# A change to a kernel

A Trainium2 kernel in raw Bass. Each change is traced through the code before it is run; then its result is given, and at the end why.

## The inputs

From the reference program:

~~~python
kernel_name = 'mk_early_fusion_d1_tok_img1024_r4_e8c935'
~~~

The reference program's inputs, by name, type and shape:

~~~text
x: float32 [32, 3, 64, 64]
txt: float32 [32, 32, 256]
L0_tok_ln1_w: float32 [768]
L0_tok_W: float32 [256, 768]
L0_tok_ln2_w: float32 [256]
L0_attn_Wq: float32 [256, 256]
L0_attn_bq: float32 [256]
L0_attn_Wk: float32 [256, 256]
L0_attn_bk: float32 [256]
L0_attn_Wv: float32 [256, 256]
L0_attn_bv: float32 [256]
L0_attn_Wo: float32 [256, 256]
L0_attn_bo: float32 [256]
L0_attn_Wks: float32 [256]
L0_attn_bks: float32 []
L0_ffn_shared_w1: float32 [256, 1024]
L0_ffn_shared_b1: float32 [1024]
L0_ffn_shared_w2: float32 [1024, 256]
L0_ffn_shared_b2: float32 [256]
L0_ffn_router_w: float32 [256, 8]
L0_ffn_router_b: float32 [8]
L0_ffn_exp_w1: float32 [8, 256, 1024]
L0_ffn_exp_b1: float32 [8, 1024]
L0_ffn_exp_w2: float32 [8, 1024, 256]
L0_ffn_exp_b2: float32 [8, 256]
~~~

## The kernel

This version passes the check below. Parts that the changes do not touch are left out, as marked.

~~~python
from contextlib import ExitStack
import numpy as np
import concourse.bass as bass
from concourse import mybir
F32 = mybir.dt.float32
BF16 = mybir.dt.bfloat16
F32R = mybir.dt.float32r
I32 = mybir.dt.int32
U32 = mybir.dt.uint32
ALU = mybir.AluOpType
ACT = mybir.ActivationFunctionType
AX = mybir.AxisListType
P = 128
IMAGES, CHANNELS, SIDE, PATCH = 32, 3, 64, 16
GRID = SIDE // PATCH
IMG_TOK = GRID * GRID
TXT_TOK = 32
SEQ = IMG_TOK + TXT_TOK
D = 256
KD = D // P
PD = CHANNELS * PATCH * PATCH
KP = PD // P
HEADS, HS = 16, 16
# ... lines 24 to 28 left out
TOKENS = IMAGES * SEQ
TILES = TOKENS // P
ROUNDS = 4
# ... lines 32 to 38 stand in the diff
SORTED = FIRST + SLOT_TILES
ORDERS = EXPERTS + 2
RING = 2
W1_AT, W2_AT = 0, KD * FF
SPLIT = W2_AT + KF * D
PIECE = 1024
KPAD = 64
def reach(engine, sem, n):
    if not isinstance(n, int) or n > 0:
        engine.wait_ge(sem, n)
class Chain:
    def __init__(self, engine, sem):
        self.engine, self.sem, self.n, self.base = engine, sem, 0, 0
    def ends(self, ins):
        ins.then_inc(self.sem, 1)
        self.n += 1
    def settled(self):
        self.engine.wait_ge(self.sem, self.base + self.n)
# ... lines 57 to 61 left out
def program(nc, a, out):
    ctx = ExitStack()
    with ctx:
        def sb(name, shape, dt=F32):
            return ctx.enter_context(nc.sbuf_tensor(name, shape, dt))
# ... lines 67 to 70 left out
        own = dram("own", [TOKENS, D])
        rows = dram("rows", [SLOT_TILES * P, D])
# ... lines 73 to 79 stand in the diff
        ones = sb("ones", [P, P], BF16)
        numbers = sb("numbers", [P, 64])
        vcols = sb("vcols", [P, 12])
        ln2_w = sb("ln2_w", [P, D])
        bo = sb("bo", [P, D])
        rb = sb("rb", [P, EXPERTS])
        rw = sb("rw", [P, KD, EXPERTS])
        w_t = sb("w_t", [P, 4, KD, D])
        h = sb("h", [P, TILES, D])
        xf = sb("xf", [P, TILES, D])
        ring = sb("ring", [P, RING, 2 * SPLIT], F32R)
        b1s = sb("b1s", [P, RING, FF])
# ... lines 92 to 103 stand in the diff
        bn = sb("bn", [P, 8, 6])
        mv = sb("mv", [P, 4, 2])
        ve = sb("ve", [P, 4])
        rstd = sb("rstd", [P, 4])
# ... lines 108 to 124 left out
        end = sb("end", [P, EXPERTS])
# ... lines 126 to 134 left out
        free_i = sb("free_i", [1, 2, EXPERTS], I32)
        with ExitStack() as early:
# ... lines 137 to 154 stand in the diff
        h_lo = sb("h_lo", [P, KF, P], F32R)
        x_hi = sb("x_hi", [P, KD, P], F32R)
        x_lo = sb("x_lo", [P, KD, P], F32R)
        y = sb("y", [P, D])
        spare_hidden = [sb("h_hi_spare", [P, KF, P], F32R), sb("h_lo_spare", [P, KF, P], F32R)]
        yr = raw[:, 0:YR_BUFS * TOP * D].rearrange("p (b c d) -> p b c d", b=YR_BUFS, c=TOP)
        sm_tri = xf_t[:, 0, 0, :]
        S = {n: sem(n) for n in (
# ... lines 163 to 169 stand in the diff
            "wo_mm", "hb_ready", "h_new", "xf_ready", "xf_kept", "xf_tr", "xf_put", "rt_mm", "rt_read", "rt_lg", "rt_exp",
            "xf_stored", "rank_mm", "cnt_ready", "slots_ready", "scattered", "w1_ready", "w2_ready",
# ... lines 172 to 176 left out
        SIDE_BANK = {"T": (6, 7, 6), "W": (7, 6, 7), "Q": (6, 7), "X": (6, 7, 6), "R": (7,), "K": (6, 7), "V": (6, 7)}
        def xn_puts(i, n):
            return KD * ((R_TILES + 1) * i + (n + 1 if n else 0))
        GROUPS = ([0], [1, 2], [3, 4, 5, 6], [7, 8, 9, 10], [11])
# ... lines 181 to 192 stand in the diff
            return tuple(a[n][o - 1] for n in ("exp_w1", "exp_w2", "exp_b1", "exp_b2"))
        def tile_rows(dst, j):
            i, n = divmod(j, R_TILES)
            if n == 0:
                return dst[R_IMG * i:R_IMG * (i + 1), 0:IMG_TOK, :]
# ... lines 198 to 200 left out
        def _(sp):
            sp.dma_start(px[:, 0], a["patches"][0:P, :]).then_inc(S["px0_loaded"], 16)
            sp.dma_start(tw_t[:], a["tok_w"].rearrange("(k p) d -> p k d", p=P)).then_inc(S["tw_loaded"], 16)
            for i in range(1, ROUNDS):
                sp.dma_start(px[:, i], a["patches"][P * i:P * (i + 1), :]).then_inc(S["px_loaded"], 16)
            for n, name in enumerate(("wq", "wk", "wv", "wo")):
                sp.dma_start(w_t[:, n], a[name].rearrange("(k p) d -> p k d", p=P)).then_inc(S["w_loaded"], 16)
# ... lines 208 to 211 left out
            sp.dma_start(sm_tri, a["c_tri"]).then_inc(S["tri_loaded"], 16)
            own_v = own.rearrange("(t p) d -> p t d", p=P)
            def store_round(i):
# ... lines 215 to 220 stand in the diff
            def load(t, table, row, first=False):
                if not first:
                    sp.wait_ge(S["x_tr"], t)
                sp.dma_start(xs[:], table[bass.ds(row, 1)].rearrange("o p d -> (o p) d")).then_inc(S["xs_loaded"], 16)
# ... lines 225 to 231 stand in the diff
            store_round(ROUNDS - 2)
# ... lines 233 to 235 left out
            sp.wait_ge(S["xf_stored"], 16 * ROUNDS)
            with sp.Fori(3, FIRST) as t:
                load(t, own_t, t)
            sp.wait_ge(S["scattered"], 16 * TOP * TILES)
# ... lines 240 to 249 left out
            for n, j in enumerate(COMBINED):
                sp.wait_ge(S["combined"], n + 1)
                sp.dma_start(tile_rows(out, j), h[:, j, :]).then_inc(S["out_stored"], 16)
            sp.wait_ge(S["out_stored"], 16 * TILES)
        @block.gpsimd
        def _(pool):
            g = nc.gpsimd
            g.memset(xf_s[:, 0, :], 0.0).then_inc(S["zero_set"], 1)
            g.memset(half[:], -0.5).then_inc(S["pool_set"], 1)
            g.memset(one8[:], 1.0).then_inc(S["fill_set"], 1)
            g.memset(pr[:], 0.0).then_inc(S["pool_set"], 1)
            g.memset(xn_t[:, :, :, SEQ:], 0.0).then_inc(S["fill_set"], 1)
            g.memset(order_f[:], 0.0).then_inc(S["fill_set"], 1)
            W_DST = ((raw[:, W1_AT:W2_AT].rearrange("p (k f) -> p k f", k=KD), S["raw1_loaded"]),
                     (raw[:, W2_AT:SPLIT].rearrange("p (k d) -> p k d", k=KF), S["raw2_loaded"]))
            def load_raw(o, layer):
                dst, loaded = W_DST[layer]
                g.dma_start(dst, weights_of(o)[layer].rearrange("(k p) c -> p k c", p=P)).then_inc(loaded, 16)
            def load_bias(o, layer):
                dst, loaded = ((b1s, b1_loaded), (b2s, b2_loaded))[layer]
# ... lines 270 to 274 left out
            def high_part(dst, piece):
                g.tensor_scalar(dst(0), piece, 1.0, 0.0, ALU.mult, ALU.add).then_inc(S["w_hi"], 1)
            def low_part(dst, piece, n):
                pool.wait_ge(S["w_hi"], n + 1)
                g.tensor_tensor(dst(SPLIT), piece, dst(0).bitcast(F32), ALU.subtract).then_inc(S["w_lo"], 1)
            PIECES = SPLIT // PIECE
            def split_layer(o, layer):
                pool.wait_ge(W_DST[layer][1], 16 * (o + 1))
                for c in range(PIECES // 2 * layer, PIECES // 2 * (layer + 1)):
                    dst, piece = split_piece(o, c)
# ... lines 285 to 290 left out
            def inverse_root(n, k, ready="ve_ready", done="rstd_ready", first=0):
                pool.wait_ge(S[ready], k)
                g.tensor_tensor(rstd[:, first:n], ve[:, first:n], half[:, first:n], ALU.pow).then_inc(S[done], 1)
            def head_root(i):
# ... lines 295 to 302 stand in the diff
            for layer in range(2):
# ... lines 304 to 307 left out
            def head_bias(i):
                pool.wait_ge(S["xn_ready"], R_TILES * (i + 1))
                for n in range(R_TILES):
# ... lines 311 to 323 stand in the diff
                pool.wait_ge(S["xf_ready"], R_TILES * i + n + 1)
                g.tensor_copy(xf[:, R_TILES * i + n, :], xf_s[:, n, :]).then_inc(S["xf_kept"], 1)
            head_bias(0)
            for i in range(ROUNDS):
# ... lines 328 to 354 stand in the diff
            for layer in range(2):
                load_raw(1, layer)
            pool.wait_ge(S["zeroed"], 16)
# ... lines 358 to 389 left out
        def _(act):
            s = nc.scalar
# ... lines 392 to 401 stand in the diff
                          xf_s[:, 0, :].unsqueeze(1).broadcast_to([P, SLOT_TILES, D])).then_inc(S["zeroed"], 16)
            act.wait_ge(S["pool_set"], 2)
            s.activation(pad[0:1, 0:1], half[0:1, 0:1], ACT.Exp).then_inc(S["pad_set"], 1)
            act.wait_ge(S["fill_set"], 3)
            def xn_tile(i, n):
                act.wait_ge(S["xn_tr"], R_TILES * i + n + 1)
                src = ps[:, SIDE_BANK["T"][n], 0:KD * P].rearrange("p (k c) -> p k c", k=KD)
                for k in range(KD):
                    for g in ((0, 1), (0,), (1,))[n]:
                        toks, at_t = (IMG_TOK, 0) if n == 0 else (TXT_TOK, IMG_TOK)
                        c = 4 * toks * g if n == 0 else 0
# ... lines 413 to 418 stand in the diff
                             bias=vcols[:, 8 + k:9 + k]).then_inc(S["k_put"], 1)
            def values(i, n):
                act.wait_ge(S["v_mm"], 2 * i + n + 1)
# ... lines 422 to 435 stand in the diff
                    .then_inc(S["xf_put"], 1)
            def router_exp(i):
                act.wait_ge(S["rt_lg"], i + 1)
                s.activation(g_exp[:], g_lg[:], ACT.Exp).then_inc(S["rt_exp"], 1)
# ... lines 440 to 466 stand in the diff
                s.copy(x_hi[:].rearrange("p k c -> p (k c)"), ps[:, 5, 0:KD * P]).then_inc(S["x_high"], 1)
# ... lines 468 to 494 left out
        def _(dve):
# ... lines 496 to 502 left out
            def variance(first, last, parts):
                ch.settled()
                for i in range(first, last):
                    ch.ends(e.bn_aggr(mv[:, i, :], bn[:, parts * i:parts * (i + 1), :]))
                ch.settled()
# ... lines 508 to 514 stand in the diff
                    dve.wait_ge(S["pn_tr"], 2 * i + c + 1)
                    e.tensor_copy(pn_t[:, i, lo:hi].rearrange("p k c -> p (k c)"), ps[:, bank, 0:P * (hi - lo)])\
                        .then_inc(S["pn_put"], 1)
            def embed(first, last):
# ... lines 519 to 522 left out
                for i in range(first, last):
                    ch.ends(e.scalar_tensor_tensor(h[:, R_TILES * i, :], h[:, R_TILES * i, :], rstd[:, i:i + 1],
                                                   pos[:], ALU.mult, ALU.add))
            dve.wait_ge(S["px0_loaded"], 16)
            statistics(2, 0, pixels(0))
            variance(0, 1, 2)
# ... lines 529 to 534 stand in the diff
                    .then_inc(S["w_put"], 1)
# ... lines 536 to 543 left out
            dve.wait_ge(S["rstd_tok"], 2)
# ... lines 545 to 547 left out
            dve.wait_ge(S["c_loaded"], 16 * C_LOADS)
            dve.wait_ge(S["rstd_tok"], 3)
# ... lines 550 to 553 left out
            def spread(i, signal):
# ... lines 555 to 561 left out
                e.tensor_scalar(ve[:, 0:R_TILES], mv[:, 0:R_TILES, 1], EPS, None, ALU.add).then_inc(S[signal], 1)
            def normalise(i, dst, signal):
                for n in range(R_TILES):
                    e.tensor_scalar(dst[:, n, :], h[:, R_TILES * i + n, :], mv[:, n, 0:1], rstd[:, n:n + 1],
                                    ALU.subtract, ALU.mult).then_inc(S[signal], 1)
# ... lines 567 to 616 stand in the diff
                h_n = h[:, R_TILES * i + n, :]
                e.tensor_tensor(h_n, ps[:, SIDE_BANK["W"][n], 0:D], h_n, ALU.add).then_inc(S["h_new"], 1)
# ... lines 619 to 621 left out
            def tail_normalise(i):
                dve.wait_ge(S["zeroed"], 16)
                dve.wait_ge(S["rstd_tail"], i + 1)
                reach(dve, S["xf_kept"], R_TILES * i)
                normalise(i, xf_s, "xf_ready")
# ... lines 627 to 630 left out
            def router_logits(i):
                dve.wait_ge(S["rt_mm"], i + 1)
                e.tensor_tensor(g_lg[:], ps[:, SIDE_BANK["R"][0], 0:R_TILES * EXPERTS]
                                .rearrange("p (n e) -> p n e", e=EXPERTS),
                                rb[:].unsqueeze(1).broadcast_to(R8), ALU.add).then_inc(S["rt_read"], 1)
# ... lines 636 to 639 left out
            def choose(i):
# ... lines 641 to 655 left out
                for c in range(TOP):
                    e.tensor_tensor(pick[:, c, R_TILES * i:R_TILES * (i + 1), :],
                                    numbers[:, 43:43 + EXPERTS].unsqueeze(1).broadcast_to(R8),
                                    g_idf[:, :, c:c + 1].broadcast_to(R8), ALU.is_equal).then_inc(S["cnt_ready"], 1)
# ... lines 660 to 663 left out
            head_normalise(0)
            turned(3)
            dve.wait_ge(S["xn_tr"], R_TILES)
            for i in range(1, ROUNDS):
# ... lines 668 to 710 stand in the diff
                dve.wait_ge(S["cnt_ready"], TOP * ROUNDS)
                e.tensor_tensor(cnt[:], pick[:, 0], pick[:, 1], ALU.add).then_inc(S["cnt_ready"], 1)
# ... lines 713 to 738 left out
            def tables():
# ... lines 740 to 743 left out
                dve.wait_ge(S["fill_set"], 3)
# ... lines 745 to 765 left out
            def bias1(t, started=True):
                s_ = slot_of(t)
                for n in range(2):
# ... lines 769 to 771 left out
                    e.tensor_tensor(hp[:, 512 * n:512 * (n + 1)], ps[:, n, :],
                                    b1s[:, bass.ds(s_, 1), 512 * n:512 * (n + 1)]
                                    .rearrange("p o f -> p (o f)"), ALU.add).then_inc(S["hp_ready"], 1)
            def h_evac(t):
                for n in range(2):
                    dve.wait_ge(S["ht_hi"], 2 * t + n + 1)
                    hi, lo = hidden(t)
                    e.tensor_tensor(lo[:, 4 * n:4 * n + 4].rearrange("p k c -> p (k c)"), ps[:, 2 + n, :],
                                    hi[:, 4 * n:4 * n + 4].rearrange("p k c -> p (k c)").bitcast(F32),
                                    ALU.subtract).then_inc(S["ht_put"], 1)
            def bias2(t):
                s_ = slot_of(t)
                dve.wait_ge(S["l2"], t + 1)
                e.tensor_tensor(y[:], ps[:, 4, 0:D], b2s[:, bass.ds(s_, 1), :]
                                .rearrange("p o f -> p (o f)"), ALU.add).then_inc(S["y_ready"], 1)
# ... lines 787 to 847 left out
            def add_shared(t):
                h_j = h[:, t - SLOT_TILES, :]
                dve.wait_ge(S["l2"], t + 1)
                e.tensor_tensor(h_j, ps[:, y_bank(t), 0:D], h_j, ALU.add).then_inc(S["y_ready"], 1)
# ... lines 852 to 871 left out
        def _(pe):
            t_ = nc.tensor
            pe.wait_ge(S["c0_loaded"], 16 * 2)
            def embed(i):
# ... lines 876 to 882 stand in the diff
                    pe.wait_ge(S["w_put"], KP)
                pe.wait_ge(S["pn_put"], 2 * (i + 1))
                for k in range(KP):
                    last = t_.matmul(ps[:, 1 + i, 0:D], pn_t[:, i, k, :], tw_t[:, k, :], start=k == 0, stop=k == KP - 1)
                last.then_inc(S["tok_mm"], 1)
            def transpose_xn(i, n):
                if n == 2:
                    pe.wait_ge(S["xn_put"], xn_puts(i, 1))
                elif i:
                    pe.wait_ge(S["v_put"], 2 * i - 1 + n)
                else:
                    pe.wait_ge(S["pn_put"], 2 * (ROUNDS - 1))
                pe.wait_ge(S["xn_ready"], R_TILES * i + n + 1)
                for k in range(KD):
                    last = t_.transpose(ps[:, SIDE_BANK["T"][n], P * k:P * (k + 1)], xn[:, n, P * k:P * (k + 1)],
                                        ident[:])
                last.then_inc(S["xn_tr"], 1)
            def project(i, n):
                w, r = divmod(n, 2)
                pe.wait_ge(S["xn_put"], xn_puts(i, 3))
# ... lines 903 to 909 stand in the diff
                last.then_inc(S["proj"], 1)
            def make_values(i, n):
                if i < 2:
                    pe.wait_ge(S["k_put"], 2 * i + n + 1)
# ... lines 914 to 923 left out
            def output(i, n):
                if n == 2:
                    pe.wait_ge(S["h_new"], R_TILES * i + 1)
                elif i + 2 < ROUNDS:
                    pe.wait_ge(S["xn_put"], xn_puts(i + 2, 2 + n))
                elif i + 1 < ROUNDS:
                    pe.wait_ge(S["v_put"], 2 * (i + 1) + 2)
                elif n == 0:
                    pe.wait_ge(S["rt_read"], i)
                else:
                    pe.wait_ge(S["xf_put"], R_TILES * i)
                pe.wait_ge(S["o_put"], 8 * (i + 1))
                for k in range(KD):
                    last = t_.matmul(ps[:, SIDE_BANK["W"][n], 0:D], o_t[:, k, n, :], w_t[:, 3, k, :],
                                     start=k == 0, stop=k == KD - 1)
                last.then_inc(S["wo_mm"], 1)
            def transpose_xf(i, n):
                if i + 2 < ROUNDS and n < 2:
                    pe.wait_ge(S["k_put"], 2 * (i + 2) + n + 1)
                elif n == 2:
                    pe.wait_ge(S["xf_put"], R_TILES * i + 1)
                pe.wait_ge(S["xf_ready"], R_TILES * i + n + 1)
                for k in range(KD):
                    last = t_.transpose(ps[:, SIDE_BANK["X"][n], P * k:P * (k + 1)], xf_s[:, n, P * k:P * (k + 1)],
                                        ident[:])
                last.then_inc(S["xf_tr"], 1)
            def route(i):
                pe.wait_ge(S["xf_put"], R_TILES * (i + 1))
                for n in range(R_TILES):
                    for k in range(KD):
                        last = t_.matmul(ps[:, SIDE_BANK["R"][0], 8 * n:8 * n + 8], xf_t[:, n, k, :], rw[:, k, :],
# ... lines 955 to 1002 stand in the diff
            for n in range(R_TILES):
# ... lines 1004 to 1009 left out
            scores(0, 0)
            for i in range(ROUNDS):
                before, after = i > 0, i + 1 < ROUNDS
                for u in range(UNITS):
# ... lines 1014 to 1055 stand in the diff
                pe.wait_ge(S["tok_done"], 1)
                last = t_.matmul(ps[:, 6, 0:TILES * EXPERTS], tri[:], cnt[:].rearrange("p t e -> p (t e)"),
# ... lines 1058 to 1065 left out
            def x_transpose(t, first=False):
                pe.wait_ge(S["xs_loaded"], 16 * (t + 1))
                if first:
                    pe.wait_ge(S["o_put"], 8 * ROUNDS)
# ... lines 1070 to 1157 left out
def constants():
# ... lines 1159 to 1161 left out
    bias = np.where(k < q, f(0), np.where(k == q, times, f(-1e30))).astype(f)
    odd = ((np.arange(P) // HS) % 2).astype(f)
    parity = np.stack([1 - odd, odd, (1 - odd) * f(HS ** -0.5), odd * f(HS ** -0.5)], 1).astype(f)
# ... lines 1165 to 1173 left out
    return {"c_ident": np.eye(P, dtype=f), "c_bias": np.tile(bias, (2, 1)), "c_parity": parity, "c_numbers": numbers,
            "c_pos": np.tile(pe, (P // IMG_TOK, 1)),
# ... lines 1176 to 1200 left out
~~~

## The check

Each version is built for the chip and then run in the instruction-level simulator with its race detector on. The run must end, and the outputs must be finite and agree with the reference within bounds. A version can fail by a data race, a semaphore race, a deadlock, NaN or inf, wrong values, a read of memory that it has not written, or a refusal by the build. The simulator fills memory that was never written with NaN and refuses most reads of bytes that still belong to an earlier tile.

## Change 1, to the kernel above

~~~diff
--- before.py
+++ after.py
@@ -32,7 +32,14 @@
 R_IMG = IMAGES // ROUNDS
 R_TOK = R_IMG * SEQ
 R_TILES = R_TOK // P
-UNITS = 8
+UNITS = 4
+QUAD = 4
+THIRD = 16
+THIRDS = SEQ // THIRD
+HALF = P // HS
+WIDTHS = tuple(THIRD * (t + 1) for t in range(THIRDS))
+STARTS = tuple(QUAD * sum(WIDTHS[:t]) for t in range(THIRDS))
+ROW = QUAD * sum(WIDTHS)
 SLOT_TILES = TOP * TOKENS // P + EXPERTS - 1
 ALL_TILES = TILES + SLOT_TILES
 FIRST = 7
@@ -73,7 +80,7 @@
         ys = dram("ys", [SLOT_TILES * P, D])
         ps = ctx.enter_context(nc.psum_tensor("ps", [P, 8, 512], F32))
         ident = sb("ident", [P, P])
-        attn_bias = sb("attn_bias", [2 * SEQ, SEQ])
+        attn_bias = sb("attn_bias", [P, ROW])
         parity = sb("parity", [P, 4])
         pos = sb("pos", [P, D])
         tri = sb("tri", [P, P], BF16)
@@ -92,12 +99,12 @@
         b2s = sb("b2s", [P, RING, D])
         xn = sb("xn", [P, R_TILES, D])
         xn_t = sb("xn_t", [P, KD, R_IMG, KPAD])
-        lg = sb("lg", [2 * SEQ, 2, 8, SEQ])
-        pr = sb("pr", [2 * SEQ, 2, 8, KPAD])
-        mx = sb("mx", [2 * SEQ, 2, 8])
-        sm = sb("sm", [2 * SEQ, 2, 8])
-        rs = sb("rs", [2 * SEQ, 2, 8])
-        p_t = sb("p_t", [KPAD + SEQ, 2, 4 * 2 * SEQ])
+        qx = sb("qx", [P, KD, HALF, R_IMG, SEQ])
+        pr = sb("pr", [P, 2, THIRDS, QUAD, KPAD])
+        mx = sb("mx", [P, 2, THIRDS, QUAD])
+        sm = sb("sm", [P, 2, THIRDS, QUAD])
+        rs = sb("rs", [P, 2, THIRDS, QUAD])
+        bq4 = sb("bq4", [P, KD])
         o_t = sb("o_t", [P, KD, R_TILES, P])
         xf_s = sb("xf_s", [P, R_TILES, D])
         xf_t = sb("xf_t", [P, R_TILES, KD, P])
@@ -137,18 +144,20 @@
             def sb_early(name, shape):
                 return early.enter_context(nc.sbuf_tensor(name, shape, F32))
             px = sb_early("px", [P, ROUNDS, PD])
-            pn = sb_early("pn", [P, ROUNDS, PD])
             pn_t = sb_early("pn_t", [P, ROUNDS, KP, P])
             tw_t = sb_early("tw_t", [P, KP, D])
+            bias3 = sb_early("bias3", [P, THIRDS, SEQ])
         xs = sb("xs", [P, D])
         raw = sb("raw", [P, SPLIT])
         with ExitStack() as middle:
             def sb_middle(name, shape):
                 return middle.enter_context(nc.sbuf_tensor(name, shape, F32))
-            qx = sb_middle("qx", [P, 2, KD, R_IMG, 2, SEQ])
             k_t = sb_middle("k_t", [P, 2, KD, R_TOK])
             v = sb_middle("v", [P, 2, R_IMG // 2, D])
-            o_odd = sb_middle("o_odd", [P, KD, 4 * SEQ])
+            o_odd = sb_middle("o_odd", [P, 2, QUAD * SEQ])
+            p_t = sb_middle("p_t", [KPAD + SEQ, 2, 2, THIRDS * P])
+            q_s = sb_middle("q_s", [P, KD, R_TOK])
+            lg = sb_middle("lg", [P, 2, ROW])
         hp = sb("hp", [P, FF])
         hg = sb("hg", [P, FF])
         h_hi = sb("h_hi", [P, KF, P], F32R)
@@ -163,7 +172,7 @@
             "c0_loaded", "c_loaded", "px0_loaded", "px_loaded", "tw_loaded", "tri_loaded", "w_loaded", "txt_loaded",
             "raw1_loaded", "raw2_loaded",
             "b1_0", "b1_1", "b2_0", "b2_1", "w_hi", "w_lo", "pad_set",
-            "zeroed", "zero_set", "fill_set", "vec_step", "pool_set", "ve_tok", "rstd_tok", "ve_tail", "rstd_tail",
+            "qx_zeroed", "bias3_loaded", "bias_set", "bq4_set", "q0_spread", "q1_spread", "zeroed", "zero_set", "fill_set", "vec_step", "pool_set", "ve_tok", "rstd_tok", "ve_tail", "rstd_tail",
             "w_put", "pn_ready", "pn_tr", "pn_put", "tok_mm", "tok_done",
             "ve_ready", "rstd_ready", "xn_ready", "xn_tr", "xn_put", "proj", "q_put", "k_put", "v_mm", "v_put",
             "scores", "logits", "shifted", "expd", "recip", "probs", "pr_tr", "pt_put", "av", "o_put",
@@ -181,12 +190,15 @@
         COMBINED = sum(GROUPS, [])
         assert sorted(COMBINED) == list(range(TILES))
         assert all(j <= FIRST + b for b, group in enumerate(GROUPS) for j in group)
+        def third(buf, n, t):
+            return buf[:, n % 2, STARTS[t]:STARTS[t] + QUAD * WIDTHS[t]].rearrange("p (b k) -> p b k", b=QUAD)
         def hidden(t):
             return spare_hidden if isinstance(t, int) and t == ALL_TILES - 2 else (h_hi, h_lo)
         def y_bank(t):
             return 5 if isinstance(t, int) and t == ALL_TILES - 1 else 4
         block = ctx.enter_context(nc.Block())
-        C_LOADS = 8
+        C_LOADS = 7
+        q_spread = [S["q0_spread"], S["q1_spread"]]
         def weights_of(o):
             if o in (0, ORDERS - 1):
                 return a["shared_w1"], a["shared_w2"], a["shared_b1"], a["shared_b2"]
@@ -215,6 +227,17 @@
                 sp.wait_ge(S["xf_kept"], R_TILES * (i + 1))
                 sp.dma_start(own_v[:, R_TILES * i:R_TILES * (i + 1), :], xf[:, R_TILES * i:R_TILES * (i + 1), :])\
                     .then_inc(S["xf_stored"], 16)
+            def spread_queries(i):
+                for k in range(KD):
+                    sp.wait_ge(S["q_put"], KD * i + k + 1)
+                    if i == 0:
+                        sp.wait_ge(S["qx_zeroed"], 1)
+                    else:
+                        sp.wait_ge(S["scores"], UNITS * (i - 1) + 2 * (k + 1))
+                    for j in range(HALF):
+                        rows_j = slice(HS * j, HS * (j + 1))
+                        sp.dma_start(qx[rows_j, k, j].rearrange("p b q -> p (b q)"), q_s[rows_j, k, :])\
+                            .then_inc(q_spread[k], 16)
             ys_v = ys.rearrange("(t p) d -> t p d", p=P)
             rows_t = rows.rearrange("(t p) d -> t p d", p=P)
             own_t = own.rearrange("(t p) d -> t p d", p=P)
@@ -225,7 +248,10 @@
             def store(n):
                 sp.wait_ge(S["y_ready"], FIRST + n + 1)
                 sp.dma_start(ys_v[bass.ds(n, 1)].rearrange("o p d -> (o p) d"), y[:]).then_inc(S["y_stored"], 16)
+            for i in range(ROUNDS - 1):
+                spread_queries(i)
             store_round(0)
+            spread_queries(ROUNDS - 1)
             store_round(1)
             sp.wait_ge(S["xf_stored"], 16 * 2)
             load(0, own_t, 0, first=True)
@@ -295,8 +321,13 @@
                 inverse_root(R_TILES, 1 + i)
             pool.wait_ge(S["pool_set"], 2)
             inverse_root(1, 1, "ve_tok", "rstd_tok")
+            g.memset(qx[:], 0.0).then_inc(S["qx_zeroed"], 1)
             inverse_root(4, 2, "ve_tok", "rstd_tok", first=1)
             inverse_root(1, 3, "ve_tok", "rstd_tok")
+            pool.wait_ge(S["bias3_loaded"], 16 * HALF)
+            for t, (at, w) in enumerate(zip(STARTS, WIDTHS)):
+                g.tensor_copy(attn_bias[:, at:at + QUAD * w].rearrange("p (b k) -> p b k", k=w),
+                              bias3[:, t:t + 1, 0:w].broadcast_to([P, QUAD, w])).then_inc(S["bias_set"], 1)
             head_root(0)
             inverse_root(4, 4, "ve_tok", "rstd_tok", first=1)
             pool.wait_ge(S["tok_done"], 1)
@@ -311,13 +342,12 @@
                     h_n = h[:, R_TILES * i + n, :]
                     g.tensor_tensor(h_n, h_n, bo[:], ALU.add).then_inc(S["hb_ready"], 1)
             def multiply(n):
-                if n < 0:
-                    return
                 pool.wait_ge(S["recip"], n + 1)
-                reach(pool, S["pr_tr"], n - 1)
-                g.tensor_tensor(pr[:, n % 2, :, 0:SEQ], lg[:, n % 2],
-                                rs[:, n % 2].unsqueeze(2).broadcast_to([2 * SEQ, 8, SEQ]), ALU.mult)\
-                    .then_inc(S["probs"], 1)
+                reach(pool, S["pr_tr"], 2 * (n - 1))
+                for t, w in enumerate(WIDTHS):
+                    g.tensor_tensor(pr[:, n % 2, t, :, 0:w], third(lg, n, t),
+                                    rs[:, n % 2, t].unsqueeze(2).broadcast_to([P, QUAD, w]), ALU.mult)\
+                        .then_inc(S["probs"], 1)
             def tail_root(i):
                 inverse_root(R_TILES, i + 1, "ve_tail", "rstd_tail")
             def keep(i, n):
@@ -328,27 +358,26 @@
                 before, after = i > 0, i + 1 < ROUNDS
                 dst, piece = split_piece(0, i)
                 for u in range(UNITS):
-                    multiply(UNITS * i + u - 1)
+                    multiply(UNITS * i + u)
                     if after and u == 0:
                         head_root(i + 1)
                     if after and u == 1:
                         head_bias(i + 1)
-                    if u == 3:
+                    if u == 1:
                         if i == 0:
                             for layer in range(2):
                                 pool.wait_ge(W_DST[layer][1], 16)
                         high_part(dst, piece)
-                    if u == 4:
-                        low_part(dst, piece, i)
-                    if before and u == 5:
+                    if before and u == 2:
                         tail_root(i - 1)
-                    if before and u == 7:
+                    if before and u == 3:
                         for n in range(R_TILES):
                             keep(i - 1, n)
+                    if u == 3:
+                        low_part(dst, piece, i)
             pool.wait_ge(S["w_lo"], PIECES)
             for layer in range(2):
                 tell_weights(0, layer)
-            multiply(UNITS * ROUNDS - 1)
             tail_root(ROUNDS - 1)
             for n in range(R_TILES):
                 keep(ROUNDS - 1, n)
@@ -392,10 +421,13 @@
             for dst, src in ((ident, a["c_ident"]), (vcols, a["vcols"])):
                 act.dma_start(dst[:], src).then_inc(S["c0_loaded"], 16)
             for dst, src in ((numbers, a["c_numbers"]),
-                             (parity, a["c_parity"]), (pos, a["c_pos"]), (attn_bias, a["c_bias"]),
+                             (parity, a["c_parity"]), (pos, a["c_pos"]),
                              (ln2_w, a["ln2_w"].partition_broadcast(P)), (bo, a["bo"].partition_broadcast(P)),
                              (rb, a["rb"].partition_broadcast(P)), (rw, a["rw"].rearrange("(k p) e -> p k e", p=P))):
                 act.dma_start(dst[:], src).then_inc(S["c_loaded"], 16)
+            for j in range(HALF):
+                act.dma_start(bias3[HS * j:HS * (j + 1)],
+                              a["c_bias"][0:SEQ].rearrange("(t q) k -> q t k", q=THIRD)).then_inc(S["bias3_loaded"], 16)
             act.wait_ge(S["zero_set"], 1)
             act.wait_ge(S["txt_loaded"], 16 * ROUNDS)
             act.dma_start(rows.rearrange("(t p) d -> p t d", p=P)[:],
@@ -413,6 +445,14 @@
                         s.copy(xn_t[:, k, 4 * g:4 * g + 4, at_t:at_t + toks].rearrange("p (a c) t -> p c a t", a=2),
                                src[:, k, c:c + 4 * toks].rearrange("p (c a t) -> p c a t", c=2, a=2))\
                             .then_inc(S["xn_put"], 1)
+            def queries(i, k):
+                if i == 0:
+                    act.wait_ge(S["bq4_set"], 1)
+                else:
+                    act.wait_ge(q_spread[k], 16 * HALF * i)
+                act.wait_ge(S["proj"], 4 * i + k + 1)
+                s.activation(q_s[:, k, :], ps[:, SIDE_BANK["Q"][k], 0:R_TOK], ACT.Identity,
+                             bias=bq4[:, k:k + 1], scale=HS ** -0.5).then_inc(S["q_put"], 1)
             def keys(i, k):
                 act.wait_ge(S["proj"], 4 * i + 2 + k + 1)
                 s.activation(k_t[:, i % 2, k, :], ps[:, SIDE_BANK["K"][k], 0:R_TOK], ACT.Identity,
@@ -422,14 +462,13 @@
                 s.copy(v[:, i % 2, 2 * n:2 * n + 2, :].rearrange("p b c -> p (b c)"), ps[:, SIDE_BANK["V"][n], :])\
                     .then_inc(S["v_put"], 1)
             def exps(n):
-                act.wait_ge(S["shifted"], n + 1)
+                act.wait_ge(S["shifted"], THIRDS * (n + 1))
                 s.activation(lg[:, n % 2], lg[:, n % 2], ACT.Exp).then_inc(S["expd"], 1)
             def put(n):
-                if n < 0:
-                    return
-                act.wait_ge(S["pr_tr"], n + 1)
                 reach(act, S["av"], n - 1)
-                s.copy(p_t[:, n % 2, :], ps[0:KPAD + SEQ, 2 + n % 2, 0:8 * SEQ]).then_inc(S["pt_put"], 1)
+                for c in range(2):
+                    act.wait_ge(S["pr_tr"], 2 * n + c + 1)
+                    s.copy(p_t[:, n % 2, c, :], ps[0:KPAD + SEQ, 2 + c, 0:THIRDS * P]).then_inc(S["pt_put"], 1)
             def ffn_input(i, n):
                 act.wait_ge(S["xf_tr"], R_TILES * i + n + 1)
                 s.copy(xf_t[:, n].rearrange("p k c -> p (k c)"), ps[:, SIDE_BANK["X"][n], 0:KD * P])\
@@ -440,27 +479,38 @@
             for n in range(R_TILES):
                 xn_tile(0, n)
             for k in range(KD):
+                queries(0, k)
+            for k in range(KD):
                 keys(0, k)
+            exps(0)
             for i in range(ROUNDS):
                 before, after = i > 0, i + 1 < ROUNDS
                 for u in range(UNITS):
-                    put(UNITS * i + u - 2)
-                    exps(UNITS * i + u)
-                    if u == 1:
-                        if i > 1:
-                            router_exp(i - 2)
+                    n = UNITS * i + u
+                    if u == 0:
                         values(i, 0)
                         values(i, 1)
-                    if after and u in (2, 3):
-                        for n in ((0, 1), (2,))[u - 2]:
-                            xn_tile(i + 1, n)
-                    if after and u in (6, 7):
-                        keys(i + 1, u - 6)
-                    if before and u == 7:
-                        for n in range(R_TILES):
-                            ffn_input(i - 1, n)
-            put(UNITS * ROUNDS - 2)
-            put(UNITS * ROUNDS - 1)
+                    if i > 1 and u == 1:
+                        router_exp(i - 2)
+                    if after and u == 1:
+                        xn_tile(i + 1, 0)
+                        xn_tile(i + 1, 1)
+                    if u < 3:
+                        exps(n + 1)
+                    if after and u == 3:
+                        keys(i + 1, 0)
+                    put(n)
+                    if after and u == 1:
+                        xn_tile(i + 1, 2)
+                    if after and u == 2:
+                        queries(i + 1, 0)
+                        queries(i + 1, 1)
+                    if after and u == 3:
+                        keys(i + 1, 1)
+                        exps(n + 1)
+                    if before and u == 3:
+                        for m in range(R_TILES):
+                            ffn_input(i - 1, m)
             router_exp(ROUNDS - 2)
             def x_evac(t):
                 act.wait_ge(S["x_tr"], t + 1)
@@ -508,7 +558,7 @@
                 e.tensor_scalar(ve[:, first:last], mv[:, first:last, 1], EPS, None, ALU.add)\
                     .then_inc(S["ve_tok"], 1)
             def scale_patches(i):
-                e.tensor_scalar(pn[:, i, :], px[:, i, :], mv[:, i, 0:1], rstd[:, i:i + 1], ALU.subtract, ALU.mult)\
+                e.tensor_scalar(px[:, i, :], px[:, i, :], mv[:, i, 0:1], rstd[:, i:i + 1], ALU.subtract, ALU.mult)\
                     .then_inc(S["pn_ready"], 1)
             def turned(i):
                 for c, (bank, lo, hi) in enumerate(((7, 0, 4), (0, 4, KP))):
@@ -529,6 +579,7 @@
             dve.wait_ge(S["rstd_tok"], 1)
             scale_patches(0)
             dve.wait_ge(S["c0_loaded"], 16 * 2)
+            e.tensor_scalar(bq4[:], vcols[:, KP:KP + KD], HS ** -0.5, None, ALU.mult).then_inc(S["bq4_set"], 1)
             dve.wait_ge(S["tw_loaded"], 16)
             for k in range(KP):
                 e.tensor_scalar(tw_t[:, k, :], tw_t[:, k, :], vcols[:, k:k + 1], None, ALU.mult)\
@@ -567,50 +618,46 @@
             def head_normalise(i):
                 dve.wait_ge(S["rstd_ready"], 1 + i)
                 normalise(i, xn, "xn_ready")
-            def queries(i, k):
-                dve.wait_ge(S["proj"], 4 * i + k + 1)
-                for par in range(2):
-                    e.tensor_scalar(qx[:, i % 2, k, :, par, :],
-                                    ps[:, SIDE_BANK["Q"][k], 0:R_TOK].rearrange("p (b q) -> p b q", q=SEQ),
-                                    vcols[:, 6 + k:7 + k], parity[:, 2 + par:3 + par], ALU.add, ALU.mult)\
-                        .then_inc(S["q_put"], 1)
             def shift(n):
                 b = n % 2
-                reach(dve, S["probs"], n - 1)
+                reach(dve, S["probs"], THIRDS * (n - 1))
                 dve.wait_ge(S["scores"], n + 1)
-                e.tensor_tensor(lg[:, b], ps[0:2 * SEQ, b, 0:8 * SEQ].rearrange("p (n k) -> p n k", k=SEQ),
-                                attn_bias[:].unsqueeze(1).broadcast_to([2 * SEQ, 8, SEQ]), ALU.add)\
-                    .then_inc(S["logits"], 1)
+                e.tensor_tensor(lg[:, b], ps[:, b, 0:ROW], attn_bias[:], ALU.add).then_inc(S["logits"], 1)
                 dve.wait_ge(S["logits"], n + 1)
-                ch.ends(e.reduce_max(mx[:, b], lg[:, b], AX.X))
-                ch.settled()
-                e.tensor_tensor(lg[:, b], lg[:, b], mx[:, b].unsqueeze(2).broadcast_to([2 * SEQ, 8, SEQ]),
-                                ALU.subtract).then_inc(S["shifted"], 1)
+                for t in range(THIRDS):
+                    ch.ends(e.reduce_max(mx[:, b, t], third(lg, n, t), AX.X))
+                ch.settled()
+                for t, w in enumerate(WIDTHS):
+                    e.tensor_tensor(third(lg, n, t), third(lg, n, t),
+                                    mx[:, b, t].unsqueeze(2).broadcast_to([P, QUAD, w]), ALU.subtract)\
+                        .then_inc(S["shifted"], 1)
             def denominators(n):
+                b = n % 2
+                dve.wait_ge(S["expd"], n + 1)
+                for t in range(THIRDS):
+                    ch.ends(e.reduce_sum(sm[:, b, t], third(lg, n, t), AX.X))
+                ch.settled()
+                e.reciprocal(rs[:, b], sm[:, b]).then_inc(S["recip"], 1)
+            def select(n):
                 if n < 0:
                     return
-                b = n % 2
-                dve.wait_ge(S["expd"], n + 1)
-                ch.ends(e.reduce_sum(sm[:, b], lg[:, b], AX.X))
-                ch.settled()
-                e.reciprocal(rs[:, b], sm[:, b]).then_inc(S["recip"], 1)
-            def select(i, g):
-                dve.wait_ge(S["av"], UNITS * i + 4 * g + 4)
+                i, u = divmod(n, UNITS)
+                k, g = divmod(u, 2)
+                dve.wait_ge(S["av"], n + 1)
                 reach(dve, S["wo_mm"], R_TILES * i)
-                for k in range(KD):
-                    o2 = ps[:, 4:6, :].rearrange("p c (a x) -> p (c a) x", a=2)[:, :, 2 * SEQ * k:2 * SEQ * (k + 1)]\
-                        .rearrange("p b (a q) -> p b a q", a=2)
-                    odd = o_odd[:, k].rearrange("p (b q) -> p b q", b=4)
-                    reach(dve, S["o_put"], 8 * i + 4 * g + 2 * k - 2)
-                    ch.ends(e.tensor_scalar(odd, o2[:, :, 1, :],
-                                            parity[:, 1:2], vcols[:, 10 + k:11 + k], ALU.mult, ALU.add))
-                    ch.settled()
-                    for dst, at_q, n_q in (
-                            (o_t[:, k, 0, 4 * IMG_TOK * g:4 * IMG_TOK * (g + 1)], 0, IMG_TOK),
-                            (o_t[:, k, 1 + g, :], IMG_TOK, TXT_TOK)):
-                        e.scalar_tensor_tensor(
-                            dst.rearrange("p (b q) -> p b q", b=4), o2[:, :, 0, at_q:at_q + n_q], parity[:, 0:1],
-                            odd[:, :, at_q:at_q + n_q], ALU.mult, ALU.add).then_inc(S["o_put"], 1)
+                o2 = ps[:, 4:6, :].rearrange("p e (a x) -> p (e a) x", a=2)[:, :, 0:2 * SEQ]\
+                    .rearrange("p b (a q) -> p b a q", a=2)
+                odd = o_odd[:, n % 2].rearrange("p (b q) -> p b q", b=QUAD)
+                reach(dve, S["o_put"], 2 * (n - 1))
+                ch.ends(e.tensor_scalar(odd, o2[:, :, 1, :], parity[:, 1:2], vcols[:, 10 + k:11 + k],
+                                        ALU.mult, ALU.add))
+                ch.settled()
+                for dst, at_q, n_q in (
+                        (o_t[:, k, 0, 4 * IMG_TOK * g:4 * IMG_TOK * (g + 1)], 0, IMG_TOK),
+                        (o_t[:, k, 1 + g, :], IMG_TOK, TXT_TOK)):
+                    e.scalar_tensor_tensor(
+                        dst.rearrange("p (b q) -> p b q", b=QUAD), o2[:, :, 0, at_q:at_q + n_q], parity[:, 0:1],
+                        odd[:, :, at_q:at_q + n_q], ALU.mult, ALU.add).then_inc(S["o_put"], 1)
             def residual(i, n):
                 dve.wait_ge(S["hb_ready"], R_TILES * (i + 1))
                 dve.wait_ge(S["wo_mm"], R_TILES * i + n + 1)
@@ -668,43 +715,40 @@
                 dve.wait_ge(S["tok_mm"], i + 1)
                 statistics(1, i, [ps[:, 1 + i, 0:D]])
             variance(1, ROUNDS, 1)
-            queries(0, 0)
             dve.wait_ge(S["tri_loaded"], 16)
             ch.ends(e.tensor_copy(tri[:], sm_tri))
             dve.wait_ge(S["rstd_tok"], 4)
             embed(1, ROUNDS)
             ch.settled()
             e.memset(ones[:], 1.0).then_inc(S["tok_done"], 1)
-            queries(0, 1)
+            dve.wait_ge(S["bias_set"], THIRDS)
+            shift(0)
             for i in range(ROUNDS):
                 before, after = i > 0, i + 1 < ROUNDS
                 for u in range(UNITS):
-                    if u == 6:
-                        select(i, 0)
-                    shift(UNITS * i + u)
-                    denominators(UNITS * i + u - 1)
+                    n = UNITS * i + u
+                    if after and u == 1:
+                        head_normalise(i + 1)
+                    denominators(n)
+                    if before and u == 2:
+                        residual(i - 1, 1)
+                    select(n - 1)
+                    if before and u == 3:
+                        tail_normalise(i - 1)
+                    if n + 1 < UNITS * ROUNDS:
+                        shift(n + 1)
                     if after and u == 0:
                         spread(i + 1, "ve_ready")
                     if i > 1 and u == 0:
                         router_logits(i - 2)
-                    if after and u == 1:
-                        head_normalise(i + 1)
                     if i > 1 and u == 1:
                         choose(i - 2)
+                    if before and u == 1:
+                        residual(i - 1, 0)
                     if before and u == 2:
-                        select(i - 1, 1)
-                    if before and u == 4:
-                        residual(i - 1, 0)
-                        residual(i - 1, 1)
-                    if before and u == 5:
                         residual(i - 1, 2)
                         tail_spread(i - 1)
-                    if after and u in (5, 6):
-                        queries(i + 1, u - 5)
-                    if before and u == 6:
-                        tail_normalise(i - 1)
-            denominators(UNITS * ROUNDS - 1)
-            select(ROUNDS - 1, 1)
+            select(UNITS * ROUNDS - 1)
             router_logits(ROUNDS - 2)
             choose(ROUNDS - 2)
             def count():
@@ -876,7 +920,7 @@
                 pe.wait_ge(S["pn_ready"], i + 1)
                 for bank, lo, hi in ((7, 0, 4), (0, 4, KP)):
                     for k in range(lo, hi):
-                        last = t_.transpose(ps[:, bank, P * (k - lo):P * (k - lo + 1)], pn[:, i, P * k:P * (k + 1)],
+                        last = t_.transpose(ps[:, bank, P * (k - lo):P * (k - lo + 1)], px[:, i, P * k:P * (k + 1)],
                                             ident[:])
                     last.then_inc(S["pn_tr"], 1)
                 if i == 0:
@@ -903,7 +947,7 @@
                 if w == 0:
                     reach(pe, S["h_new"], R_TILES * (i - 2) + 2 + r)
                 else:
-                    pe.wait_ge(S["q_put"], 4 * i + 2 * (r + 1))
+                    pe.wait_ge(S["q_put"], KD * i + r + 1)
                 for k in range(KD):
                     last = t_.matmul(ps[:, SIDE_BANK["QK"[w]][r], 0:R_TOK], w_t[:, w, k, P * r:P * (r + 1)],
                                      xn_t[:, k, :, 0:SEQ], start=k == 0, stop=k == KD - 1)
@@ -955,48 +999,43 @@
                                          start=k == 0, stop=k == KD - 1)
                 last.then_inc(S["rt_mm"], 1)
             def scores(i, u):
-                g, r = divmod(u, 4)
-                if u == 0:
-                    pe.wait_ge(S["q_put"], 4 * (i + 1))
-                    pe.wait_ge(S["k_put"], 2 * (i + 1))
-                reach(pe, S["logits"], UNITS * i + u - 1)
-                for b in range(4):
-                    for k in range(KD):
-                        c, at_b = SEQ * (4 * g + b), SEQ * block_of(b, k)
-                        last = t_.matmul(ps[0:2 * SEQ, u % 2, at_b:at_b + SEQ],
-                                         qx[32 * r:32 * (r + 1), i % 2, k, 4 * g + b].rearrange("p a q -> p (a q)"),
-                                         k_t[32 * r:32 * (r + 1), i % 2, k, c:c + SEQ], start=True, stop=True)
+                k, g = divmod(u, 2)
+                n = UNITS * i + u
+                if g == 0:
+                    pe.wait_ge(q_spread[k], 16 * HALF * (i + 1))
+                    pe.wait_ge(S["k_put"], KD * i + k + 1)
+                reach(pe, S["logits"], n - 1)
+                for t, (at, w) in enumerate(zip(STARTS, WIDTHS)):
+                    for b in range(QUAD):
+                        c = QUAD * g + b
+                        last = t_.matmul(ps[:, n % 2, at + w * b:at + w * (b + 1)],
+                                         qx[:, k, :, c, THIRD * t:THIRD * (t + 1)],
+                                         k_t[:, i % 2, k, SEQ * c:SEQ * c + w], start=True, stop=True)
                 last.then_inc(S["scores"], 1)
-            def block_of(b, k):
-                return 4 * (b // 2) + 2 * k + b % 2
             def transpose_probs(n):
-                if n < 0:
-                    return
-                b2 = n % 2
-                pe.wait_ge(S["probs"], n + 1)
-                reach(pe, S["pt_put"], n - 1)
-                for c in range(4):
-                    last = t_.transpose(ps[0:KPAD + SEQ, 2 + b2, 2 * SEQ * c:2 * SEQ * (c + 1)],
-                                        pr[:, b2, 2 * c:2 * c + 2, :].rearrange("p n k -> p (n k)")
-                                        [:, 0:KPAD + SEQ], ident[0:2 * SEQ, 0:2 * SEQ])
-                last.then_inc(S["pr_tr"], 1)
+                pe.wait_ge(S["probs"], THIRDS * (n + 1))
+                for c in range(2):
+                    reach(pe, S["pt_put"], 2 * (n - 1) + c + 1)
+                    for t in range(THIRDS):
+                        last = t_.transpose(ps[0:KPAD + SEQ, 2 + c, P * t:P * (t + 1)],
+                                            pr[:, n % 2, t, 2 * c:2 * c + 2, :].rearrange("p b k -> p (b k)")
+                                            [:, 0:KPAD + SEQ], ident[:])
+                    last.then_inc(S["pr_tr"], 1)
             def attend(n):
-                if n < 0:
-                    return
                 i, u = divmod(n, UNITS)
-                g, r = divmod(u, 4)
-                pe.wait_ge(S["pt_put"], UNITS * i + u + 1)
+                k, g = divmod(u, 2)
+                pe.wait_ge(S["pt_put"], 2 * (n + 1))
                 if u == 0:
                     pe.wait_ge(S["v_put"], 2 * (i + 1))
-                if r == 0:
-                    reach(pe, S["o_put"], 8 * i + 4 * g)
-                for b in range(4):
-                    for k in range(KD):
-                        keys, c = slice(KPAD * (b % 2), KPAD * (b % 2) + SEQ), 2 * (b // 2) + k
-                        at_b = 256 * (b // 2) + 2 * SEQ * k
-                        last = t_.matmul(ps[32 * r:32 * (r + 1), 4 + b % 2, at_b:at_b + 2 * SEQ],
-                                         v[keys, i % 2, 2 * g + b // 2, P * k + 32 * r:P * k + 32 * (r + 1)],
-                                         p_t[keys, u % 2, 2 * SEQ * c:2 * SEQ * (c + 1)], start=True, stop=True)
+                reach(pe, S["o_put"], 2 * n)
+                for c in range(2):
+                    for r in range(4):
+                        for b in range(2):
+                            keys = slice(KPAD * b, KPAD * b + SEQ)
+                            last = t_.matmul(ps[32 * r:32 * (r + 1), 4 + b, 256 * c:256 * c + 2 * SEQ],
+                                             v[keys, i % 2, 2 * g + c, P * k + 32 * r:P * k + 32 * (r + 1)],
+                                             p_t[keys, n % 2, c, :].rearrange("p (t j q) -> p j t q", t=THIRDS, j=HALF)
+                                             [:, 2 * r:2 * r + 2], start=True, stop=True)
                 last.then_inc(S["av"], 1)
             for i in range(ROUNDS - 1):
                 embed(i)
@@ -1014,42 +1053,37 @@
                     n = UNITS * i + u
                     if u + 1 < UNITS:
                         scores(i, u + 1)
-                    if after and u == 3:
-                        transpose_xn(i + 1, 2)
-                    if before and u == 4:
-                        output(i - 1, 1)
-                    if after and u == 5:
-                        project(i + 1, 1)
-                    if after and u == 6:
-                        project(i + 1, 2)
-                    if before and u == 7:
-                        transpose_xf(i - 1, 0)
-                    transpose_probs(n - 1)
-                    attend(n - 2)
-                    if u == 1:
+                    if u == 0:
                         make_values(i, 0)
                         make_values(i, 1)
-                    if after and u == 2:
+                    if after and u == 1:
                         transpose_xn(i + 1, 0)
                         transpose_xn(i + 1, 1)
-                    if before and u == 3:
+                    if before and u == 2:
+                        output(i - 1, 2)
+                    if after and u == 3:
+                        project(i + 1, 2)
+                    transpose_probs(n)
+                    if after and u == 1:
+                        transpose_xn(i + 1, 2)
+                    if before and u == 1:
                         output(i - 1, 0)
-                    if before and u == 4:
-                        output(i - 1, 2)
-                    if after and u == 4:
+                    if after and u == 2:
                         project(i + 1, 0)
-                    if after and u == 6:
+                    if after and u == 3:
                         project(i + 1, 3)
+                    attend(n)
+                    if before and u == 1:
+                        output(i - 1, 1)
+                    if after and u == 2:
+                        project(i + 1, 1)
                 if after:
                     scores(i + 1, 0)
                 if before:
-                    transpose_xf(i - 1, 1)
-                    transpose_xf(i - 1, 2)
+                    for n in range(R_TILES):
+                        transpose_xf(i - 1, n)
                     if after:
                         route(i - 1)
-            transpose_probs(UNITS * ROUNDS - 1)
-            attend(UNITS * ROUNDS - 2)
-            attend(UNITS * ROUNDS - 1)
             route(ROUNDS - 2)
             def rank():
                 pe.wait_ge(S["cnt_ready"], TOP * ROUNDS + 1)
~~~

### Trace

1. Hunks in order.
   - Constants: UNITS 8→4, WIDTHS (16,32,48), STARTS (0,64,192), ROW 384, HALF 8.
   - Buffers: attn_bias [P,384]; permanent qx, pr, mx/sm/rs, bq4; early bias3, `pn` gone; middle p_t, q_s, lg, o_odd.
   - Semaphores: qx_zeroed, bias3_loaded, bias_set, bq4_set, q0_spread, q1_spread. C_LOADS 8→7.
   - SP: spread_queries DMAs q_s→qx.
   - Pool: qx memset, bias copies, multiply in thirds, new unit schedule.
   - ACT: bias3 DMAs, queries, put in two halves, new schedule.
   - DVE: in-place px, bq4, shift, denominators, select per unit, new schedule.
   - PE: scores, transpose_probs, attend, new schedule, banks 0–7.

2. Loads. Is C_LOADS right? The list now holds numbers, parity, pos, ln2_w, bo, rb, rw: seven. bias3 has its own semaphore, 8 DMAs, and the pool waits for `16 * HALF` = 128. Closed.

3. Overlays. Early spans px 0–12288, pn_t –24576, tw_t –30720, bias3 –31296. After it, xs and raw take 0–17408, then k_t –23552 and v –31744. Can v overwrite bias3 while the pool copies it? ACT runs `exps(0)` before `values(0, 0)`. exps(0) waits for shifted 3, and DVE reaches shift(0) only after `dve.wait_ge(S["bias_set"], THIRDS)`. Ordered. p_t, now under x_hi, x_lo and y, is last read by attend(15); x_transpose waits for o_put 32, and 16 selects of 2 give 32.

4. Space. The printed permanent tensors come to about 162,300 bytes, and xs, raw and middle add 45,568: about 207,900 of about 212,800. Some 4,900 bytes remain for small tensors on left-out lines, so the total cannot be formed and the printed lines show no overflow.

5. In-place px. DVE scales px after statistics and a settled variance; the PE waits for pn_ready i+1 and reads px. Identical source and destination patterns do not partially overlap, which is the case the Trainium skill's VectorE page warns about. Closed.

6. Queries. q_s = in·0.25 + bq4, where bq4 = vcols[6:8]·0.25, the same value as (in+b)·0.25. The bq4_set wait covers round 0, and rows of q_s are rewritten only after q_spread[k] ≥ 128·i. qx[k] is rewritten after scores ≥ 4(i-1)+2(k+1), the last reader of that k. The memset leaves zeros outside each head's 16 rows, so K=128 is correct. Values and order hold.

7. Softmax counts. For n=5, shift waits for probs 12, meaning multiply(3) is done with slot 1. exps waits for shifted 18, multiply for pr_tr 8, and transpose half c for pt_put 9+c. Each equals the exact count of its predecessor. For n=0 all reaches vanish. Pads of pr stay zero, since only 0:w is written. Attend writes bank 4+b at 256c, and o2's (e a) order matches that.

8. Round 0, PE against DVE. scores(0,1) writes bank 1, whose embed result DVE read before head_normalise(0), hence before the projections. shift(1) to shift(3) find their scores; select(0) to select(3) have i=0 or, for select(3), still `divmod(3, 4)` = (0, 3), so `reach(dve, S["wo_mm"], 0)` issues nothing. Round 0 flows, and spread(1) and head_normalise(1) are fed by head_root(1).

9. Round 1, unit 0 (n=4). DVE: denominators(4), select(3), shift(5), then spread(2). select(3) raises o_put to 8. PE: scores(1,1), make_values, transpose_probs(4), attend(4), which waits for o_put 8. av reaches 5. No block.

10. Round 1, unit 1 (n=5) on DVE. The order is head_normalise(2), denominators(5), `select(n - 1)` = select(4), shift(6), then `if before and u == 1: residual(i - 1, 0)`. select(4) has i=1, u=0. It waits for av 5, which is met, and then for `reach(dve, S["wo_mm"], R_TILES * i)` = 3. Who gives wo_mm its third increment?

11. Each output call adds one to wo_mm. In round 1 the PE issues `output(i - 1, 0)` and `output(i - 1, 1)` at u==1, and `output(i - 1, 2)` only at u==2. output(0,2) begins with `pe.wait_ge(S["h_new"], R_TILES * i + 1)` = 1. h_new comes only from residual, and residual(0,0) stands behind select(4) in DVE's own order. The third increment therefore needs an instruction queued behind the wait that needs it.

12. Is there another edge that frees it? The PE does not even reach output(0,2). At u==1 it issues output(0,0), then attend(5), which waits for o_put `2 * n` = 10; select(4) supplies 9 and 10 and is stuck. wo_mm stops at 1, since output(0,1) follows attend(5). Moving DVE alone past this point is impossible, as its waits are in program order. The old schedule avoided the shape: the first select of a round ran at u==6, after residuals at u==4 and u==5.

13. Remaining places, briefly. project(2,0) would need h_new 2 from residual(0,1) at u==2, which is placed before its select and alone would be sound. tail_normalise and transpose_xf have their k_put and xf_ready sources. SP's spread_queries(3) after store_round(0) needs keep(0) in round 1, never reached now. make_values' waits for i ≥ 2 are left out and matter only later.

14. Weighing: space is unprovable from the print, and no race was found before round 1. The cycle of steps 10 to 12 holds on every schedule: DVE waits for wo_mm 3, whose output waits for h_new 1, produced by DVE later, while the PE is stopped in attend(5). The run is forecast to stop in round 1, unit 1, with no instruction able to proceed.

Verdict before the run: it deadlocks (chance of passing: 3 in 100).

### Result

The version was refused by the build.

~~~text
AssertionError: matmul: the stationary operand (lhsT) lowers to [[6144, 128], [384, 8], [1, 16]], which must be a [K, M] pattern with exactly one free dimension (got 3 dims including the partition dim); slice or rearrange lhsT so its free dims merge (the compiler back end: "RHS AP can only have one free dimension")
  line 1226, in build: program(nc, aps, out, **kw)
  line 915, in program: @block.tensor
  line 1049, in _: scores(0, 0)
  line 1011, in scores: last = t_.matmul(ps[:, n % 2, at + w * b:at + w * (b + 1)],
~~~

## Trying a fix

The message refuses the lhsT of `scores(0, 0)`: step 6144 over 128 partitions, then [384, 8] and [1, 16]. In `qx` `[P, KD, HALF, R_IMG, SEQ]` heads lie R_IMG * SEQ = 384 elements apart and a third holds 16 queries, so the changed `qx[:, k, :, c, ...]` cannot merge. The repair lays each image's third as 128 adjacent elements, head before query, since `bias3` and `p_t` use that order; memset and DMA follow. The printed `v` slices have one free dimension. Steps 10 to 12 found the deadlock this refusal hid. `select` needs tiles 0 and 1 read for g=0, tile 2 only for g=1. Besides, output(0,1) must precede attend(5), and its xn_tile(2,2) must precede exps(6), which waits for shift(6) behind select(4).

~~~diff
--- before.py
+++ after.py
@@ -100,5 +100,5 @@
         xn = sb("xn", [P, R_TILES, D])
         xn_t = sb("xn_t", [P, KD, R_IMG, KPAD])
-        qx = sb("qx", [P, KD, HALF, R_IMG, SEQ])
+        qx = sb("qx", [P, KD, R_IMG * THIRDS, HALF, THIRD])
         pr = sb("pr", [P, 2, THIRDS, QUAD, KPAD])
         mx = sb("mx", [P, 2, THIRDS, QUAD])
@@ -237,5 +237,5 @@
                     for j in range(HALF):
                         rows_j = slice(HS * j, HS * (j + 1))
-                        sp.dma_start(qx[rows_j, k, j].rearrange("p b q -> p (b q)"), q_s[rows_j, k, :])\
+                        sp.dma_start(qx[rows_j, k, :, j, :], q_s[rows_j, k, :].rearrange("p (x q) -> p x q", q=THIRD))\
                             .then_inc(q_spread[k], 16)
             ys_v = ys.rearrange("(t p) d -> t p d", p=P)
@@ -496,4 +496,5 @@
                         xn_tile(i + 1, 0)
                         xn_tile(i + 1, 1)
+                        xn_tile(i + 1, 2)
                     if u < 3:
                         exps(n + 1)
@@ -501,6 +502,4 @@
                         keys(i + 1, 0)
                     put(n)
-                    if after and u == 1:
-                        xn_tile(i + 1, 2)
                     if after and u == 2:
                         queries(i + 1, 0)
@@ -645,5 +644,5 @@
                 k, g = divmod(u, 2)
                 dve.wait_ge(S["av"], n + 1)
-                reach(dve, S["wo_mm"], R_TILES * i)
+                reach(dve, S["wo_mm"], R_TILES * i - 1 + g)
                 o2 = ps[:, 4:6, :].rearrange("p e (a x) -> p (e a) x", a=2)[:, :, 0:2 * SEQ]\
                     .rearrange("p b (a q) -> p b a q", a=2)
@@ -1010,5 +1009,5 @@
                         c = QUAD * g + b
                         last = t_.matmul(ps[:, n % 2, at + w * b:at + w * (b + 1)],
-                                         qx[:, k, :, c, THIRD * t:THIRD * (t + 1)],
+                                         qx[:, k, THIRDS * c + t].rearrange("p j q -> p (j q)"),
                                          k_t[:, i % 2, k, SEQ * c:SEQ * c + w], start=True, stop=True)
                 last.then_inc(S["scores"], 1)
@@ -1069,4 +1068,5 @@
                     if before and u == 1:
                         output(i - 1, 0)
+                        output(i - 1, 1)
                     if after and u == 2:
                         project(i + 1, 0)
@@ -1074,6 +1074,4 @@
                         project(i + 1, 3)
                     attend(n)
-                    if before and u == 1:
-                        output(i - 1, 1)
                     if after and u == 2:
                         project(i + 1, 1)
~~~

The stationary operand becomes one run of 128 elements, and `qx` keeps its 24,576 bytes per partition. select(4) now waits for wo_mm 2, which output(0,0) and output(0,1) give before attend(5); select(5) waits for 3, after residual(0,0) has freed output(0,2). transpose_xn(2,2) depends only on multiply(5), so ACT can copy it before exps(6). The risk is in left-out waits of `make_values` and the prologue, and in the 16-element DMA runs; the printed counts close. Chance of passing: 72 in 100.

The patched version passed the check.

The run confirms that the patched version builds and passes; it was not run on a chip. The patch cures the fault for the check. The reordering was not tested apart, so it alone is not proven. ACT gives up starting exps(6) before xn_tile(2,2). "depends only on multiply(5)" is false: `transpose_xn(2, 2)` also waits for xn_put 20 and xn_ready 9.

## Why change 1 failed

The rule for the operand comes from the message: a stationary operand has exactly one free dimension, so every slice of it must merge into one run of steps. The kernel before the change kept it with `qx[32 * r:32 * (r + 1), i % 2, k, 4 * g + b]`, whose dims `a q` lie together as 2·48 = 96 elements.

The second fault has its own rule. A wait that protects a buffer may count only reads that can finish before it; if a counted read depends on an instruction queued behind the wait, neither proceeds. Here `o_t` has one copy, so its reads by `output(i - 1, n)` must end before `select` overwrites those tiles. The old schedule met this by running `select(i, 0)` at u==6, after the residuals at u==4 and u==5.

On a chip. The build refuses this version, so no program exists and nothing reaches a chip.

The trace in hindsight. Step 6 treated `qx` only for values and order and closed with "Values and order hold". Step 8 counted scores without quoting the matmul's operand. Neither lowered the new stationary slice to steps. Step 8 also turns one edge round: spread(1) is not fed by head_root(1). It raises `ve_ready`, which head_root(1) waits for, and only head_normalise(1) waits for what head_root(1) signals.

Steps 10 to 12 hold by the code, though that cycle was never run. The build stops before it could be met, so step 14's forecast of a stop in round 1 and the verdict of a deadlock were wrong about how this version fails. Step 12 also leaves out one edge: output(0,1) waits for xn_tile(2,2), which ACT issued behind exps(6), and exps(6) needs shift(6), queued behind select(4). The patched version breaks both cycles, by the smaller wait in `select` for g=0 and by the new places of `output` and `xn_tile`.

Step 3 is incomplete: p_t's bytes 33280–39424 also lie under the end of `h_lo` and part of `h_hi_spare`, not only `x_hi`, `x_lo` and `y`.

To carry over. When a change gives a matmul a new sliced stationary operand, write out its steps and counts from the tensor's declared shape and check that the free dims merge into one, before tracing semaphores.
